# Tensor-engine input and bias products regrouped by contraction half, with the prologue's waits split to match

A Trainium2 kernel in raw Bass, reviewed for correctness before it was run.

## The reference

~~~python
import numpy as np
import jax
import jax.numpy as jnp
def _softmax(x, axis=-1):
    return jax.nn.softmax(x, axis=axis)
def _gelu(x):
    return jax.nn.gelu(x, approximate=True)
def _silu(x):
    return jax.nn.silu(x)
def _sigmoid(x):
    return jax.nn.sigmoid(x)
def _layernorm(x, axis=-1, eps=1e-05):
    m = jnp.mean(x, axis=axis, keepdims=True)
    v = jnp.var(x, axis=axis, keepdims=True)
    return (x - m) / jnp.sqrt(v + eps)
def _scatter_add(tgt, idx, src, axis=0):
    return tgt.at[idx].add(src)
def _segment_sum(src, seg, n):
    return jax.ops.segment_sum(src, seg, n)
kernel_name = 'mk_cond_resid_d1_seqx_r4_f2d16c'
def setup_inputs(seed: int=0):
    np.random.seed(seed)
    _w = jnp.asarray
    def _rec_inputs():
        import jax
        import jax.numpy as jnp
        _rk = jax.random.key(seed)
        x = -0.000125 + 0.9999 * jax.random.normal(jax.random.fold_in(_rk, 1), (8, 512, 256), jnp.float32)
        _lenS = 512 - jax.random.randint(jax.random.fold_in(_rk, 7), (8,), 0, max(1, 512 // 4) + 1, jnp.int32)
        _lenS2 = 512 - jax.random.randint(jax.random.fold_in(_rk, 8), (8,), 0, max(1, 512 // 4) + 1, jnp.int32)
        cond_1024 = -0.00493535 + 1.00056 * jax.random.normal(jax.random.fold_in(_rk, 11), (8, 256), jnp.float32)
        return (x, cond_1024)
    x, cond_1024 = _rec_inputs()
    def _L0_cond_setup():
        import jax, jax.numpy as jnp
        import numpy as np
        INPUT_DIM = 256
        LATENT_DIM = 256
        key = jax.random.key(seed)
        ks = jax.random.split(key, 8)
        B, T = (64, 128)
        concat_dim = INPUT_DIM + LATENT_DIM
        s = lambda fan_in: 1.0 / np.sqrt(fan_in)
        return {'x': jax.random.normal(ks[0], (B, T, INPUT_DIM), dtype=jnp.float32), 'h0': jax.random.normal(ks[1], (B, LATENT_DIM), dtype=jnp.float32), 'w_W': jax.random.uniform(ks[2], (concat_dim, 2 * LATENT_DIM), jnp.float32, -s(concat_dim), s(concat_dim)), 'w_b': jax.random.uniform(ks[3], (2 * LATENT_DIM,), jnp.float32, -s(concat_dim), s(concat_dim)), 'wx_W': jax.random.uniform(ks[4], (INPUT_DIM, LATENT_DIM), jnp.float32, -s(INPUT_DIM), s(INPUT_DIM)), 'wx_b': jax.random.uniform(ks[5], (LATENT_DIM,), jnp.float32, -s(INPUT_DIM), s(INPUT_DIM)), 'wh_W': jax.random.uniform(ks[6], (LATENT_DIM, LATENT_DIM), jnp.float32, -s(LATENT_DIM), s(LATENT_DIM)), 'wh_b': jax.random.uniform(ks[7], (LATENT_DIM,), jnp.float32, -s(LATENT_DIM), s(LATENT_DIM))}
    _L0_cond_all = _L0_cond_setup()
    _L0_cond_in = {k: v for k, v in _L0_cond_all.items() if k in ('w_W', 'w_b', 'wx_W', 'wx_b', 'wh_W', 'wh_b')}
    del _L0_cond_all
    return {'x': x, 'cond_1024': cond_1024, 'L0_cond_w_W': _L0_cond_in['w_W'], 'L0_cond_w_b': _L0_cond_in['w_b'], 'L0_cond_wx_W': _L0_cond_in['wx_W'], 'L0_cond_wx_b': _L0_cond_in['wx_b'], 'L0_cond_wh_W': _L0_cond_in['wh_W'], 'L0_cond_wh_b': _L0_cond_in['wh_b']}
def reference(x, cond_1024, L0_cond_w_W, L0_cond_w_b, L0_cond_wx_W, L0_cond_wx_b, L0_cond_wh_W, L0_cond_wh_b):
    import jax
    import jax.numpy as jnp
    def _L0_cond_ref(x, h0, w_W, w_b, wx_W, wx_b, wh_W, wh_b):
        import jax, jax.numpy as jnp
        import numpy as np
        INPUT_DIM = 256
        LATENT_DIM = 256
        xT = jnp.swapaxes(x, 0, 1)
        def step(h, x_t):
            fused = jax.nn.sigmoid(jnp.concatenate([x_t, h], axis=-1) @ w_W + w_b)
            hidden_state, output_state = jnp.split(fused, 2, axis=-1)
            memory_state = x_t @ wx_W + wx_b + hidden_state * (h @ wh_W + wh_b)
            h_new = output_state * h + (1.0 - output_state) * jnp.tanh(memory_state)
            return (h_new, h_new)
        _, hs = jax.lax.scan(step, h0, xT)
        return jnp.swapaxes(hs, 0, 1)
    x = x + _L0_cond_ref(x, cond_1024, L0_cond_w_W, L0_cond_w_b, L0_cond_wx_W, L0_cond_wx_b, L0_cond_wh_W, L0_cond_wh_b)
    return x
_drawn_inputs = setup_inputs
def setup_inputs(seed=0):
    import zlib
    import numpy as np
    out = dict(_drawn_inputs(seed))
    spreads = {}
    factors = {'L0_cond_w_b': 8.0, 'L0_cond_wh_b': 3.805}
    for name, (base, spread) in spreads.items():
        noise = np.random.default_rng([zlib.crc32(name.encode()), seed]).standard_normal(out[name].shape)
        drawn = base * np.exp(spread * noise) if base else spread * noise
        out[name] = jnp.asarray(drawn.astype(out[name].dtype))
    for name, factor in factors.items():
        out[name] = (out[name] * factor).astype(out[name].dtype)
    return out
~~~

## The kernel before

This version passed the check below.

~~~python
import concourse.bass as bass
from concourse import mybir
from contextlib import ExitStack
def gated_recurrence(nc, x, h0, w_state, w_input, bias, out):
    fp32 = mybir.dt.float32
    bf16 = mybir.dt.bfloat16
    ALU = mybir.AluOpType
    ACT = mybir.ActivationFunctionType
    AX = mybir.AxisListType
    P = 128
    B = h0.shape[2]
    KC = h0.shape[1]
    G = KC * B
    T = x.shape[1] // G
    PARTS = 3
    GATES = w_state.shape[2] // (KC * P)
    R, Z, C = range(GATES)
    BIASES = GATES + 1
    HIDDEN, CANDIDATE = 2, 3
    SLOTS = PARTS + 1
    GROUP = 8
    BLOCK = 2 * GROUP
    NB = T // BLOCK
    ctx = ExitStack()
    with ctx:
        def sb(name, shape, dt):
            return ctx.enter_context(nc.sbuf_tensor(name, shape, dt))
        def pb(name):
            return ctx.enter_context(nc.psum_tensor(name, [P, 512], fp32))
        def sem(name):
            return ctx.enter_context(nc.semaphore(name))
        X = sb("X", [P, NB + 1, BLOCK * G], fp32)
        xsplit = sb("xsplit", [P, 2, PARTS, GROUP * G], fp32)
        wi32 = sb("wi32", [P, KC, GATES * KC * P], fp32)
        ws32 = sb("ws32", [P, KC, GATES * KC * P], fp32)
        wi = sb("wi", [P, PARTS, KC, GATES * KC * P], bf16)
        ws = sb("ws", [P, PARTS, KC, GATES * KC * P], bf16)
        bias32 = sb("bias32", [P, P], fp32)
        bparts = sb("bparts", [P, PARTS, P], bf16)
        brows = sb("brows", [P, P], bf16)
        pick = sb("pick", [P, BIASES * KC, GROUP * B], bf16)
        hist = sb("hist", [P, 2, PARTS, 2 * G], fp32)
        h0_sb = sb("h0_sb", [P, G], fp32)
        reset_row = sb("reset_row", [P, SLOTS * G], fp32)
        mix_row = sb("mix_row", [P, 2 * G], fp32)
        update = sb("update", [P, G], fp32)
        warm = sb("warm", [P, 1], fp32)
        bank_r = [pb(f"bank_r{i}") for i in range(2)]
        bank_z = [pb(f"bank_z{i}") for i in range(2)]
        bank_c = [pb(f"bank_c{i}") for i in range(2)]
        chain = pb("bank_chain")[:, 0:(3 + SLOTS) * G]
        reset_sum = chain[:, 0:G]
        candidate_row = chain[:, G:3 * G]
        memory = chain[:, 3 * G:]
        bank_zs = pb("bank_zs")
        update_sum = bank_zs[:, 0:G]
        weights_in = [sem(f"weights_in{k}") for k in range(2 * KC)]
        bias_in, h0_in, x_first_in = sem("bias_in"), sem("h0_in"), sem("x_first_in")
        x_in = sem("x_in")
        warm_zeroed = sem("warm_zeroed")
        zeroed = sem("zeroed")
        rows_filled = sem("rows_filled")
        consts_ready = sem("consts_ready")
        bias_steps = sem("bias_steps")
        first_ready, rest_ready = sem("first_ready"), sem("rest_ready")
        second_ready, third_ready = sem("second_ready"), sem("third_ready")
        input_copied, input_mid, input_split = ([sem(f"input_{step}{g}") for g in range(2)]
                                                for step in ("copied", "mid", "split"))
        state_ready = sem("state_ready")
        mid_ready = sem("mid_ready")
        low_ready = sem("low_ready")
        reset_summed = sem("reset_summed")
        update_summed = sem("update_summed")
        reset_reduced = sem("reset_reduced")
        update_reduced = sem("update_reduced")
        update_ready = sem("update_ready")
        memory_ready = sem("memory_ready")
        y_ready = sem("y_ready")
        memory_operands = sem("memory_operands")
        state_operands = sem("state_operands")
        y_out = sem("y_out")
        CONSTS = 2 * PARTS
        block = ctx.enter_context(nc.Block())
        def state(q, part=0):
            return hist[:, q, part, 1::2]
        def state_upper(q, part):
            return hist[:, q, part, :].bitcast(bf16)[:, 3::4]
        def upper(words):
            return words.bitcast(bf16)[:, 1::2]
        def split_input(engine, nc_engine, g):
            engine.wait_ge(input_copied[g], 1)
            nc_engine.tensor_tensor(xsplit[:, g, 1, :], xsplit[:, g, 0, :], upper(xsplit[:, g, 0, :]),
                                    ALU.subtract).then_inc(input_mid[g], 1)
            engine.wait_ge(input_mid[g], 1)
            nc_engine.tensor_tensor(xsplit[:, g, 2, :], xsplit[:, g, 1, :], upper(xsplit[:, g, 1, :]),
                                    ALU.subtract).then_inc(input_split[g], 1)
        def part_sums(bank, sg):
            return bank[:, sg * PARTS * G:(sg + 1) * PARTS * G].rearrange("p (k c) -> p k c", k=PARTS)
        def memory_sums(par, sg):
            return bank_c[par][:, sg * SLOTS * G:(sg + 1) * SLOTS * G]
        pieces = [(w32[:, kc, :], [w[:, i, kc, :] for i in range(PARTS)], dram[:, kc, :])
                  for w32, w, dram in ((wi32, wi, w_input), (ws32, ws, w_state)) for kc in range(KC)]
        @block.sync
        def _(sp):
            def load(to, n, loaded):
                sp.dma_start(X[:, bass.ds(to, 1), :].rearrange("p a c -> p (a c)"),
                             x[:, bass.ds(n * (BLOCK * G), BLOCK * G)]).then_inc(loaded, 16)
            def store(n):
                sp.wait_ge(y_ready, n * BLOCK + BLOCK)
                sp.dma_start(out[:, bass.ds(n * (BLOCK * G), BLOCK * G)],
                             X[:, bass.ds(n, 1), :].rearrange("p a c -> p (a c)")).then_inc(y_out, 16)
            for k, (words, parts, dram) in enumerate(pieces):
                sp.dma_start(words, dram).then_inc(weights_in[k], 16)
                if k == 0:
                    load(0, 0, x_first_in)
            load(1, 1, x_in)
            with sp.Fori(0, NB - 2) as n:
                sp.wait_ge(x_in, n * 16 + 16)
                load(n + 2, n + 2, x_in)
                store(n)
            sp.wait_ge(x_in, (NB - 1) * 16)
            load(NB, NB - 1, x_in)
            store(NB - 2)
            store(NB - 1)
            sp.wait_ge(y_out, 16 * NB)
            sp.wait_ge(x_in, 16 * NB)
        @block.gpsimd
        def _(pool):
            nc.gpsimd.memset(warm[:, :], 0.0).then_inc(warm_zeroed, 1)
            nc.gpsimd.memset(brows[:, :], 0.0).then_inc(zeroed, 1)
            nc.gpsimd.memset(pick[:, :, :], 0.0).then_inc(zeroed, 1)
            pool.wait_ge(zeroed, 2)
            for i in range(PARTS):
                if i >= 1:
                    pool.wait_ge(consts_ready, i)
                v = pick[32 * i:32 * i + 32, :, :]
                nc.gpsimd.affine_select(out=v, in_=v, compare_op=ALU.not_equal, fill=1.0, base=0,
                                        pattern=[[-1, BIASES * KC], [0, GROUP * B]], channel_multiplier=1
                                        ).then_inc(consts_ready, 1)
            pool.wait_ge(consts_ready, PARTS)
            pool.wait_ge(bias_in, 16)
            nc.gpsimd.tensor_copy(bparts[:, 0, :], bias32[:, :]).then_inc(bias_steps, 1)
            pool.wait_ge(bias_steps, 1)
            nc.gpsimd.tensor_tensor(bias32[:, :], bias32[:, :], bparts[:, 0, :], ALU.subtract).then_inc(bias_steps, 1)
            pool.wait_ge(bias_steps, 2)
            nc.gpsimd.tensor_copy(bparts[:, 1, :], bias32[:, :]).then_inc(bias_steps, 1)
            pool.wait_ge(bias_steps, 3)
            nc.gpsimd.tensor_tensor(bparts[:, 2, :], bias32[:, :], bparts[:, 1, :], ALU.subtract).then_inc(bias_steps, 1)
            pool.wait_ge(bias_steps, 4)
            for i in range(PARTS):
                if i >= 1:
                    pool.wait_ge(consts_ready, PARTS + i)
                rows = slice(32 * i, 32 * i + 32)
                nc.gpsimd.tensor_copy(brows[rows, :], bparts[rows, i, :]).then_inc(consts_ready, 1)
            pool.wait_ge(consts_ready, CONSTS)
            split_input(pool, nc.gpsimd, 1)
            with pool.Fori(0, NB) as n:
                for s in range(BLOCK):
                    pool.wait_ge(low_ready, n * BLOCK + (s + 2))
                    y = X[:, bass.ds(n, 1), s * G:(s + 1) * G].rearrange("p a c -> p (a c)")
                    nc.gpsimd.tensor_tensor(y, y, state(1 - s % 2), ALU.add).then_inc(y_ready, 1)
        @block.scalar
        def _(act):
            act.dma_start(h0_sb[:, :], h0.rearrange("p k b -> p (k b)")).then_inc(h0_in, 16)
            act.dma_start(bias32[:, :], bias).then_inc(bias_in, 16)
            act.wait_ge(warm_zeroed, 1)
            nc.scalar.activation(warm[:, :], warm[:, :], ACT.Sigmoid)
            def copy_input(g):
                nc.scalar.activation(xsplit[:, g, 0, :], X[:, 0, g * GROUP * G:(g + 1) * GROUP * G],
                                     ACT.Copy).then_inc(input_copied[g], 1)
            for first in range(0, len(pieces), KC):
                for k in range(first, first + KC):
                    words, parts, _ = pieces[k]
                    act.wait_ge(weights_in[k], 16)
                    nc.scalar.activation(parts[0], words, ACT.Copy).then_inc(first_ready, 1)
                    if k == 0:
                        act.wait_ge(x_first_in, 16)
                        copy_input(0)
                for k in range(first, first + KC):
                    words, parts, _ = pieces[k]
                    act.wait_ge(rest_ready, k + 1)
                    nc.scalar.activation(parts[1], words, ACT.Copy).then_inc(second_ready, 1)
                    if k == 0:
                        copy_input(1)
            act.wait_ge(rows_filled, 3)
            with act.Fori(0, NB) as n:
                for s in range(BLOCK):
                    q, par, sg = s % 2, s // GROUP, s % GROUP
                    act.wait_ge(reset_reduced, n * BLOCK + (s + 1))
                    nc.scalar.activation(reset_row[:, SLOTS - 1::SLOTS], reset_sum, ACT.Sigmoid
                                         ).then_inc(memory_operands, 1)
                    act.wait_ge(update_reduced, n * BLOCK + (s + 1))
                    nc.scalar.activation(update[:, :], update_sum, ACT.Sigmoid).then_inc(update_ready, 1)
                    if s >= 1:
                        act.wait_ge(y_ready, n * BLOCK + s)
                    nc.scalar.activation(mix_row[:, 0::2], update_sum, ACT.Sigmoid, scale=-1.0)
                    act.wait_ge(memory_ready, n * BLOCK + (s + 1))
                    nc.scalar.activation(candidate_row[:, 1::2], memory[:, SLOTS - 1::SLOTS], ACT.Tanh
                                         ).then_inc(state_operands, 1)
                    if s == 0:
                        act.wait_ge(x_in, n * 16 + 16)
                    if sg == 0:
                        nc.scalar.activation(
                            xsplit[:, par, 0, :],
                            X[:, bass.ds(n + 1, 1), par * GROUP * G:(par + 1) * GROUP * G].rearrange("p a c -> p (a c)"),
                            ACT.Copy)
        @block.vector
        def _(dve):
            nc.vector.memset(candidate_row, 0.0).then_inc(rows_filled, 1)
            nc.vector.memset(reset_row[:, :], 1.0).then_inc(rows_filled, 1)
            dve.wait_ge(rows_filled, 2)
            nc.vector.memset(reset_row[:, 0::SLOTS], 0.0).then_inc(rows_filled, 1)
            dve.wait_ge(h0_in, 16)
            nc.vector.tensor_copy(state(0), h0_sb[:, :]).then_inc(state_ready, 1)
            dve.wait_ge(state_ready, 1)
            nc.vector.tensor_tensor(state(0, 1), state(0), state_upper(0, 0), ALU.subtract).then_inc(mid_ready, 1)
            dve.wait_ge(mid_ready, 1)
            nc.vector.tensor_tensor(state(0, 2), state(0, 1), state_upper(0, 1), ALU.subtract).then_inc(low_ready, 1)
            for first in range(0, len(pieces), KC):
                for k in range(first, first + KC):
                    words, parts, _ = pieces[k]
                    dve.wait_ge(first_ready, k + 1)
                    nc.vector.tensor_tensor(words, words, parts[0], ALU.subtract).then_inc(rest_ready, 1)
                    if k == 0:
                        split_input(dve, nc.vector, 0)
                for k in range(first, first + KC):
                    words, parts, _ = pieces[k]
                    dve.wait_ge(second_ready, k + 1)
                    nc.vector.tensor_tensor(parts[2], words, parts[1], ALU.subtract).then_inc(third_ready, 1)
            with dve.Fori(0, T, BLOCK) as t:
                for s in range(BLOCK):
                    q, par, sg, new = s % 2, s // GROUP, s % GROUP, 1 - s % 2
                    dve.wait_ge(reset_summed, t + (s + 1))
                    nc.vector.tensor_reduce(reset_sum, part_sums(bank_r[par], sg).rearrange("p k c -> p c k"),
                                            AX.X, ALU.add).then_inc(reset_reduced, 1)
                    dve.wait_ge(update_summed, t + (s + 1))
                    nc.vector.tensor_reduce(update_sum, part_sums(bank_z[par], sg).rearrange("p k c -> p c k"),
                                            AX.X, ALU.add).then_inc(update_reduced, 1)
                    two_a_step = dve.snap(t * 2 + 2 * (s + 1))
                    dve.wait_ge(memory_operands, two_a_step)
                    nc.vector.tensor_tensor_scan(memory, reset_row[:, :], memory_sums(par, sg), 0.0,
                                                 ALU.mult, ALU.add).then_inc(memory_ready, 1)
                    dve.wait_ge(update_ready, t + (s + 1))
                    nc.vector.tensor_tensor(mix_row[:, 1::2], update[:, :], state(q), ALU.mult
                                            ).then_inc(state_operands, 1)
                    dve.wait_ge(state_operands, two_a_step)
                    nc.vector.tensor_tensor_scan(hist[:, new, 0, :], candidate_row, mix_row[:, :], 0.0,
                                                 ALU.mult, ALU.add).then_inc(state_ready, 1)
                    dve.wait_ge(state_ready, t + (s + 2))
                    nc.vector.tensor_tensor(state(new, 1), state(new), state_upper(new, 0),
                                            ALU.subtract).then_inc(mid_ready, 1)
                    dve.wait_ge(mid_ready, t + (s + 2))
                    nc.vector.tensor_tensor(state(new, 2), state(new, 1), state_upper(new, 1),
                                            ALU.subtract).then_inc(low_ready, 1)
                    if sg == 1:
                        nc.vector.tensor_tensor(xsplit[:, par, 1, :], xsplit[:, par, 0, :],
                                                upper(xsplit[:, par, 0, :]), ALU.subtract)
                    if sg == 2:
                        nc.vector.tensor_tensor(xsplit[:, par, 2, :], xsplit[:, par, 1, :],
                                                upper(xsplit[:, par, 1, :]), ALU.subtract)
        @block.tensor
        def _(pe):
            def weights(w, part, kc, gate, o):
                c = (gate * KC + o) * P
                return w[:, part, kc, c:c + P]
            def state_parts(q, n, kc):
                return hist[:, q, 0:n, :].bitcast(bf16)[:, :, 3 + 4 * B * kc:4 * B * (kc + 1):4]
            def input_parts(g, first, n, kc):
                words = xsplit[:, g, first:first + n, :].rearrange("p i (t k b) -> p i t k b", k=KC, b=B)[:, :, :, kc, :]
                return words.bitcast(bf16)[:, :, :, 1::2]
            def step_sums(gate, par, sg, n, o):
                if gate == C:
                    return memory_sums(par, sg).rearrange("p (o b k) -> p o k b", o=KC, k=SLOTS)[:, o, 0:n, :]
                return part_sums((bank_r, bank_z)[gate][par], sg)[:, 0:n, o * B:(o + 1) * B]
            def group_sums(bias_of, par, o, n=1):
                if bias_of in (HIDDEN, CANDIDATE):
                    v = bank_c[par][:, 0:GROUP * SLOTS * G].rearrange("p (t o b k) -> p t o b k", o=KC, b=B, k=SLOTS)
                    return v[:, :, o, :, 0 if bias_of == HIDDEN else SLOTS - 1]
                v = (bank_r, bank_z)[bias_of][par][:, 0:GROUP * PARTS * G]
                return v.rearrange("p (t k c) -> p k t c", k=PARTS, c=G)[:, 0:n, :, o * B:(o + 1) * B]
            PAIRS = [(2, 0, 1), (1, 1, 1), (0, 2, 1), (1, 0, 1), (0, 1, 1), (0, 0, 1)]
            SLOT_PAIRS = [(2, 0, 1), (1, 0, 2), (0, 0, 3)]
            def input_products(par):
                for bias_of, gate in ((HIDDEN, None), (CANDIDATE, C), (R, R), (Z, Z)):
                    for o in range(KC):
                        yield (group_sums(bias_of, par, o), brows[:, :], pick[:, bias_of * KC + o, :],
                               o == 0 and bias_of != CANDIDATE)
                    if gate is None:
                        continue
                    for o in range(KC):
                        for kc in range(KC):
                            for i, j, n in PAIRS if gate == C else SLOT_PAIRS:
                                yield (group_sums(bias_of, par, o, n), weights(wi, i, kc, gate, o),
                                       input_parts(par, j, n, kc), False)
            def issue(product):
                to, stationary, moving, first = product
                nc.tensor.matmul(to, stationary, moving, start=first, stop=True, skip_group_check=True)
            pe.wait_ge(third_ready, KC)
            pe.wait_ge(input_split[0], 1)
            pe.wait_ge(consts_ready, CONSTS)
            for product in input_products(0):
                issue(product)
            pe.wait_ge(third_ready, 2 * KC)
            pe.wait_ge(input_split[1], 1)
            with nc.Fori(0, T, BLOCK, engines=[mybir.EngineType.PE], hint_back_edge=True) as t:
                for s in range(BLOCK):
                    q, par, sg = s % 2, s // GROUP, s % GROUP
                    if sg == 0:
                        ahead = list(input_products(1 - par))
                        each = len(ahead) // GROUP
                    def state_products(gate, i, n):
                        for o in range(KC):
                            for kc in range(KC):
                                last = nc.tensor.matmul(step_sums(gate, par, sg, n, o), weights(ws, i, kc, gate, o),
                                                        state_parts(q, n, kc), start=False, stop=True,
                                                        skip_group_check=True)
                        return last
                    pe.wait_ge(state_ready, t + (s + 1))
                    state_products(R, 2, 1)
                    state_products(Z, 2, 1)
                    pe.wait_ge(mid_ready, t + (s + 1))
                    state_products(R, 1, 2)
                    state_products(C, 2, 1)
                    pe.wait_ge(low_ready, t + (s + 1))
                    state_products(R, 0, 3).then_inc(reset_summed, 1)
                    state_products(Z, 1, 3)
                    state_products(Z, 0, 3).then_inc(update_summed, 1)
                    state_products(C, 1, 3)
                    state_products(C, 0, 3).then_inc(memory_operands, 1)
                    for product in ahead[sg * each:(sg + 1) * each]:
                        issue(product)
def kernel(x, cond_1024, L0_cond_w_W, L0_cond_w_b, L0_cond_wx_W, L0_cond_wx_b, L0_cond_wh_W, L0_cond_wh_b):
    import numpy as np
    import concourse.bacc as bacc
    from concourse.bass_utils import run_bass_kernel_spmd
    x, h0 = np.asarray(x), np.asarray(cond_1024)
    w_W, w_b = np.asarray(L0_cond_w_W), np.asarray(L0_cond_w_b)
    wx_W, wx_b = np.asarray(L0_cond_wx_W), np.asarray(L0_cond_wx_b)
    wh_W, wh_b = np.asarray(L0_cond_wh_W), np.asarray(L0_cond_wh_b)
    B, T, D = x.shape
    P = 128
    KC = D // P
    def rows(w):
        return np.ascontiguousarray(w.reshape(KC, P, -1).transpose(1, 0, 2))
    arrays = {
        "x": np.ascontiguousarray(x.reshape(B, T, KC, P).transpose(3, 1, 2, 0).reshape(P, T * KC * B)),
        "h0": np.ascontiguousarray(h0.reshape(B, KC, P).transpose(2, 1, 0)),
        "w_state": rows(np.concatenate([w_W[D:], wh_W], axis=1)),
        "w_input": rows(np.concatenate([w_W[:D], wx_W], axis=1)),
        "bias": np.concatenate([np.pad(b.reshape(-1, P), ((0, 32 - b.size // P), (0, 0)))
                                for b in 3 * [np.concatenate([w_b, wh_b, wx_b])]] + [np.zeros((32, P), w_b.dtype)]),
    }
    nc = bacc.Bacc("TRN2", target_bir_lowering=False, num_devices=1)
    args = [nc.dram_tensor(name, a.shape, mybir.dt.from_np(a.dtype), kind="ExternalInput").ap()
            for name, a in arrays.items()]
    out = nc.dram_tensor("y", arrays["x"].shape, mybir.dt.float32, kind="ExternalOutput").ap()
    gated_recurrence(nc, *args, out)
    r = run_bass_kernel_spmd(nc, [arrays], core_ids=[0])
    y = r.results[0]["y"]
    return np.ascontiguousarray(y.reshape(P, T, KC, B).transpose(3, 1, 2, 0).reshape(B, T, D))
~~~

## The change

The change lets the tensor engine start earlier in the prologue. All bias products are issued as soon as the constants are ready, and the input products of each contraction half `kc` follow as soon as that half's three-way weight split has landed. The old generator becomes two list builders, `bias_products(par)` and `input_products(par, kc)`. The main loop joins them into the same look-ahead list, spread over the eight steps of a group.

~~~diff
--- before.py
+++ after.py
@@ -279,35 +279,36 @@
                 v = (bank_r, bank_z)[bias_of][par][:, 0:GROUP * PARTS * G]
                 return v.rearrange("p (t k c) -> p k t c", k=PARTS, c=G)[:, 0:n, :, o * B:(o + 1) * B]
             PAIRS = [(2, 0, 1), (1, 1, 1), (0, 2, 1), (1, 0, 1), (0, 1, 1), (0, 0, 1)]
             SLOT_PAIRS = [(2, 0, 1), (1, 0, 2), (0, 0, 3)]
-            def input_products(par):
-                for bias_of, gate in ((HIDDEN, None), (CANDIDATE, C), (R, R), (Z, Z)):
-                    for o in range(KC):
-                        yield (group_sums(bias_of, par, o), brows[:, :], pick[:, bias_of * KC + o, :],
-                               o == 0 and bias_of != CANDIDATE)
-                    if gate is None:
-                        continue
-                    for o in range(KC):
-                        for kc in range(KC):
-                            for i, j, n in PAIRS if gate == C else SLOT_PAIRS:
-                                yield (group_sums(bias_of, par, o, n), weights(wi, i, kc, gate, o),
-                                       input_parts(par, j, n, kc), False)
+            def bias_products(par):
+                return [(group_sums(bias_of, par, o), brows[:, :], pick[:, bias_of * KC + o, :],
+                         o == 0 and bias_of != CANDIDATE)
+                        for bias_of in (HIDDEN, CANDIDATE, R, Z) for o in range(KC)]
+            def input_products(par, kc):
+                return [(group_sums(gate, par, o, n), weights(wi, i, kc, gate, o), input_parts(par, j, n, kc), False)
+                        for gate in (C, R, Z) for o in range(KC)
+                        for i, j, n in (PAIRS if gate == C else SLOT_PAIRS)]
             def issue(product):
                 to, stationary, moving, first = product
                 nc.tensor.matmul(to, stationary, moving, start=first, stop=True, skip_group_check=True)
-            pe.wait_ge(third_ready, KC)
+            pe.wait_ge(consts_ready, CONSTS)
+            for product in bias_products(0):
+                issue(product)
             pe.wait_ge(input_split[0], 1)
-            pe.wait_ge(consts_ready, CONSTS)
-            for product in input_products(0):
-                issue(product)
+            for kc in range(KC):
+                pe.wait_ge(third_ready, kc + 1)
+                for product in input_products(0, kc):
+                    issue(product)
             pe.wait_ge(third_ready, 2 * KC)
             pe.wait_ge(input_split[1], 1)
             with nc.Fori(0, T, BLOCK, engines=[mybir.EngineType.PE], hint_back_edge=True) as t:
                 for s in range(BLOCK):
                     q, par, sg = s % 2, s // GROUP, s % GROUP
                     if sg == 0:
-                        ahead = list(input_products(1 - par))
+                        ahead = bias_products(1 - par)
+                        for kc in range(KC):
+                            ahead += input_products(1 - par, kc)
                         each = len(ahead) // GROUP
                     def state_products(gate, i, n):
                         for o in range(KC):
                             for kc in range(KC):
~~~

## The check

The check is the build for the chip, then a run in the instruction-level simulator with its race detector on. The run must end, and the outputs must be finite and agree with the reference within bounds. The ways it can end:

A. it passes
B. a data race: two accesses to the same memory (SBUF, PSUM or DRAM) that nothing orders, a PSUM bank conflict among them
C. a semaphore race: a wait that different increments can meet, or an increment or clear that is not ordered with a wait and can change what the wait sees
D. deadlock or hang: instructions wait on each other for ever, whether the build finds the cycle, the simulator stops, or the run times out
E. NaN or inf turns up in an output or on the way
F. wrong values: finite, but they differ from the reference by more than the check allows
G. a read of memory that was never written or still holds another tile's data, or an access out of bounds
H. the build refuses the kernel: no space, an operand or instruction that the hardware rules do not allow, or a check of the builder such as low-precision accumulation
I. the chip stops the program with an error

## The review, before the run

**Product counts.** B = 8, KC = 2, G = 16, T = 512, NB = 32. Biases give 4·2 = 8 products. One `kc` gives 2·6 (C) + 2·3 (R) + 2·3 (Z) = 24. The total is 8 + 48 = 56, as before, so `each` is 7 and no product is dropped.

**Prologue waits.** `pe.wait_ge(third_ready, kc + 1)` matches the order of `pieces`: `wi` half 0, `wi` half 1, then `ws`. DVE raises `third_ready` only after `second_ready`, which follows `first_ready`, so all three parts of that half are written. `consts_ready` at 6 covers `brows` and `pick`. `input_split[0]` covers `xsplit[:, 0]`. None of these producers waits on PE, so no cycle forms.

**Bank reuse.** At sg = 0 the first seven products now reach `bank_c`, `bank_r` and `bank_z` of `1 - par`; before, the first ones reached only `bank_c`. The last readers are the previous step's two reductions and the memory scan. The reductions pass through `reset_reduced`/`update_reduced`, ACT, and `memory_operands`/`update_ready` back to DVE. The scan passes through `memory_ready` and `state_operands`. All precede the `state_ready` that PE awaits at that step, so the earlier start is ordered.

**xsplit.** PE still reads `xsplit[:, 1 - par]` while ACT and DVE refill `xsplit[:, par]`. ACT's refill at sg = 0 follows `memory_ready`, which needs that step's PE increment of `memory_operands`. That increment follows every earlier look-ahead read. Safe.

**Accumulation bits.** The Trainium skill's PSUM page says a first-matmul flag clears the bits of its whole bank. Each bank still has exactly one start: HIDDEN o = 0, R o = 0 and Z o = 0. Each is the first product into its bank. R and Z slots 1 and 2 are overwritten at kc = 0 and accumulated at kc = 1. Safe.

**Where the C products land.** This place deserves the least trust. `R, Z, C = range(GATES)` makes C = 2, and `HIDDEN, CANDIDATE = 2, 3` makes HIDDEN = 2 as well. The number 2 therefore names a weight gate in one space and a bias row/slot in the other.

The old generator kept the two apart with the pair `(CANDIDATE, C)`. It called `group_sums(bias_of, ...)` with 3 and `weights(...)` with 2. The new `input_products` calls `group_sums(gate, par, o, n)` with gate = C = 2.

Inside `group_sums`, `0 if bias_of == HIDDEN else SLOTS - 1` then selects slot 0 instead of slot 3. The shape [P, 8, 8] is the same and the columns lie in the same bank. Slot 0 has its bits set by the HIDDEN bias and slot 3 is still written by the CANDIDATE bias. No build rule, uninitialised read or race exposes the swap.

The scan uses `reset_row` = (0, 1, 1, r) per element, so its fourth output is r·(s0 + s1 + s2) + s3. The old result was r·(h@wh_W + wh_b) + x@wx_W + wx_b, as the reference asks. The new result is r·(h@wh_W + wh_b + x@wx_W) + wx_b.

The error before the tanh is (1 − r)·(x@wx_W). `wx_W` is uniform within ±1/16, with standard deviation about 0.036. Over 256 unit-variance inputs the product has standard deviation about 0.58. With r near 0.5 the error is about 0.29 per element at every step. It feeds the state through (1 − z)·tanh, leaving errors of order 0.1 in outputs of order 1. That is far beyond a bound suited to this three-part bf16 arithmetic. All values stay finite.

R and Z are unaffected, because their gate numbers equal their bias numbers.

**Chances.** A 2%, B 1%, C 0.5%, D 0.5%, E 0.5%, F 94%, G 0.5%, H 0.5%, I 0.5%.

Forecast: F

## The result

The version gave wrong values.

~~~text
output 0 (8, 512, 256): relative error 1.183e-01 (under 2e-2 is asked for); farthest at (7, 393, 91): -1.0881210565567017 for -0.5544750094413757
~~~

## The repair

A later version passed the same check. Against the failing version:

~~~diff
--- before.py
+++ after.py
@@ -285,8 +285,8 @@
                          o == 0 and bias_of != CANDIDATE)
                         for bias_of in (HIDDEN, CANDIDATE, R, Z) for o in range(KC)]
             def input_products(par, kc):
-                return [(group_sums(gate, par, o, n), weights(wi, i, kc, gate, o), input_parts(par, j, n, kc), False)
-                        for gate in (C, R, Z) for o in range(KC)
+                return [(group_sums(bias_of, par, o, n), weights(wi, i, kc, gate, o), input_parts(par, j, n, kc), False)
+                        for bias_of, gate in ((CANDIDATE, C), (R, R), (Z, Z)) for o in range(KC)
                         for i, j, n in (PAIRS if gate == C else SLOT_PAIRS)]
             def issue(product):
                 to, stationary, moving, first = product
~~~

## Why

The fault is in the new `input_products`. It passes the weight gate where the bias row is expected: `group_sums(gate, par, o, n)` under `for gate in (C, R, Z)`.

Two numberings meet here. `R, Z, C = range(GATES)` gives C = 2. `HIDDEN, CANDIDATE = 2, 3` gives HIDDEN = 2 and CANDIDATE = 3. For R and Z the gate number equals the bias number, so nothing changes. For the candidate it does not.

Called with 2, `group_sums` still takes the `bank_c` branch, because `if bias_of in (HIDDEN, CANDIDATE)` holds. It then returns `v[:, :, o, :, 0 if bias_of == HIDDEN else SLOTS - 1]`, which is now slot 0 rather than slot 3. All 24 candidate products of a group (2 halves × 2 values of `o` × 6 `PAIRS`) land there. Slot 3 keeps only the candidate bias.

The memory scan runs over four slots per element with `reset_row` equal to 0, 1, 1, r. It yields r·(s0 + s1 + s2) + s3.

- Before the change, s0 to s2 held h@wh_W + wh_b, and s3 held x@wx_W + wx_b. That is the reference's `memory_state`.
- After it, x@wx_W sits in s0, and the result is r·(h@wh_W + wh_b + x@wx_W) + wx_b.

The input term is multiplied by the reset gate, so the argument of tanh is off by (1 − r)·(x@wx_W) in size. With `wx_W` uniform within ±1/16 and 256 inputs of about unit variance, x@wx_W has a standard deviation near 0.58. With r near 0.5, that is an error of about 0.29 in every step. Tanh and the update gate carry it into the state and the output. The reported relative error of 1.183e-01 fits that size. The worst element, about -1.09 for -0.55, is off by roughly 0.53.

Nothing stops the run earlier. Slots 0 and 3 have the same shape and stride in the same bank. The HIDDEN bias writes slot 0 and the CANDIDATE bias writes slot 3 before these products, so no unwritten memory is read. The writes stay ordered by semaphores (in the prologue half 0 now waits for a lower count of `third_ready`), and the values stay finite.

The repair changes two lines. `for bias_of, gate in ((CANDIDATE, C), (R, R), (Z, Z))` restores both numbers, and `group_sums(bias_of, par, o, n)` uses the right one. `weights(...)` and the choice of `PAIRS` keep using `gate`, which was correct throughout. This is a cure: it puts the products back in the slot that the scan does not scale.

The rest of the original change stands in the passing version: the split by `kc`, `bias_products`, the reordered waits and `ahead += input_products(1 - par, kc)`. None of it is needed to explain the failure.

The evidence holds one error figure per output and no intermediate values. The exact 1.183e-01 was not derived here, and no dump of the bank's slots is shown.

## On a chip

Yes: the matmul's output address is fixed in the program, so a chip would also add the input term into slot 0 and return wrong finite numbers; nothing in the wrong index itself would raise an error. This rests on the code's arithmetic; no chip run is shown.

## The review in hindsight

The review was right in letter and in cause. The deciding step was to ask what the number 2 means inside `group_sums`: "The number 2 therefore names a weight gate in one space and a bias row/slot in the other." From there it followed the slot through `0 if bias_of == HIDDEN else SLOTS - 1` into the scan's `reset_row` pattern. It then wrote the new formula beside the reference's, which turned a suspicious index into a sized error. Its estimate, "errors of order 0.1 in outputs of order 1", matches the relative error of 1.183e-01.

It also explained why no other letter came first: the wrong slot has the same shape and bank and is already written. Its closing of the waits, bank reuse and accumulation bits agrees with the repaired version, which keeps all of those changes and passes. No real flaw shows.

## What to carry to other kernels

When a refactor merges two loop variables into one, list the values of each constant family that the remaining variable now indexes. Here C and HIDDEN were both 2, and the old pair `(CANDIDATE, C)` was what kept the two meanings apart.
If the wrong index picks a region of equal shape that is already initialised and equally ordered, neither the build nor the race detector need object. Write out the formula the consumer then computes and compare it with the reference term by term.
Members of the loop whose two numbers happen to agree, as R and Z do here, say nothing about the one that differs.
